# A change to a kernel

A Trainium2 kernel in raw Bass. Each change is traced through the code before it is run; then its result is given, and at the end why.

## The inputs

From the reference program:

~~~python
kernel_name = 'mk_adaln_d2_jaxref_r8_0104d7'
~~~

The reference program's inputs, by name, type and shape:

~~~text
L0_attn_x: float32 [8, 512, 128]
L0_attn_Wqkv: float32 [128, 384]
L0_attn_Wproj: float32 [128, 128]
L0_attn_bproj: float32 [128]
L0_attn_alpha: float32 [16]
L0_attn_beta: float32 [16]
L0_attn_gamma: float32 [16]
L0_attn_A: float32 [4, 16, 16]
L0_attn_Wphi1: float32 [4, 16, 8]
L0_attn_bphi1: float32 [4, 8]
L0_attn_Wphi2: float32 [4, 8, 2]
L0_attn_bphi2: float32 [4, 2]
L0_attn_Wpsi1: float32 [4, 16, 16]
L0_attn_bpsi1: float32 [4, 16]
L0_attn_ln_g: float32 [4, 16]
L0_attn_ln_b: float32 [4, 16]
L0_attn_Wpsi2: float32 [4, 16, 2]
L0_attn_bpsi2: float32 [4, 2]
L0_attn_mixing: float32 [4]
L0_attn_temp_scale: float32 []
L0_ffn_router_kernel_DE: float32 [128, 8]
L0_ffn_kernel_gating_EDF: float32 [8, 128, 256]
L0_ffn_kernel_up_EDF: float32 [8, 128, 256]
L0_ffn_kernel_down_EFD: float32 [8, 256, 128]
L0_c: float32 [8, 128]
L0_wmod: float32 [128, 768]
L1_attn_w_qkv: float32 [384, 128]
L1_attn_w_out: float32 [128, 128]
L1_attn_b_out: float32 [128]
L1_ffn_router_w: float32 [32, 128]
L1_ffn_router_bias: float32 [32]
L1_ffn_gate_w: float32 [32, 128, 128]
L1_ffn_up_w: float32 [32, 128, 128]
L1_ffn_down_w: float32 [32, 128, 128]
L1_ffn_sgate_w: float32 [512, 128]
L1_ffn_sup_w: float32 [512, 128]
L1_ffn_sdown_w: float32 [128, 512]
L1_c: float32 [8, 128]
L1_wmod: float32 [128, 768]
~~~

## The kernel

This version passes the check below. Parts that the changes do not touch are left out, as marked.

~~~python
from contextlib import ExitStack
import concourse.bass as bass
from concourse import mybir
F32 = mybir.dt.float32
F32R = mybir.dt.float32r
U32 = mybir.dt.uint32
ALU = mybir.AluOpType
ACT = mybir.ActivationFunctionType
AX = mybir.AxisListType
P = 128
NH = 16
HD = P // NH
HG = 4
NG = NH // HG
TOK = 512
NT = TOK // P
TEMPERATURE = 0.72
EPS = 1e-5
EXPERTS = [8, 32]
PER_EXPERT = [2, 1]
SHARED = [0, 4]
TOPK = [2, 4]
CHUNKS = [EXPERTS[l] * PER_EXPERT[l] + SHARED[l] for l in range(2)]
SHIFT_ROWS = 2
COPY0 = 8
M_SA, M_CA, M_GA, M_GAB, M_SB, M_CB, M_GB, M_PER = 0, 1, 2, 3, 4, 5, 6, 7
M_VAL = 14
# ... lines 28 to 43 stand in the diff
C_HEAD = 264
C_RQ, C_RK = 280, 296
C_RT = 312
C_BM = 440
C_IOTA = 504
C_SEL = 536
C_COLS = 568
# ... lines 51 to 55 left out
A_Q, A_K, A_V, A_O, A_COLS = 0, 512, 1024, 1152, 1280
def kernel_body(nc, xT, attw, alpha, beta, modw, consts, kaw, ffg, ffu, ffd0, ffg1, ffu1, ffd1,
                                 router0, router1, rbias, outT):
    NB = xT.shape[0]
    ctx = ExitStack()
    with ctx:
        def sb(name, shape, dt=F32):
# ... lines 63 to 75 stand in the diff
        rb = sb("rb", [P, EXPERTS[1]])
        MC = max(CHUNKS)
        whi = sb("whi", [P, 2, MC, P], F32R)
        wlo = sb("wlo", [P, 2, MC, P], F32R)
        wdn = sb("wdn", [P, MC, P])
        modb = sb("modb", [P, NB, M_COLS])
        mbn = sb("mbn", [P, 2])
# ... lines 83 to 86 left out
        msgn = sb("msgn", [P, 2, 2, NB])
        hsum = sb("hsum", [P, NB])
        kd = sb("kd", [P, 2, NB, NH])
        xn = sb("xn", [P, TOK])
        xa = sb("xa", [P, TOK])
        xe = sb("xe", [P, TOK])
        xc = sb("xc", [P, TOK])
        sq = sb("sq", [P, TOK])
# ... lines 95 to 101 stand in the diff
        pr = sb("pr", [P, P_TILES, TOK])
        stage = pr[:, :, :].rearrange("p a c -> p (a c)")
        alph = stage[:, 3 * TOK:4 * TOK]
        kw = xa[:, 0:K_COLS]
        kt = stage[:, 4 * TOK:4 * TOK + 14 * P].rearrange("p (a b) -> p a b", b=P)
        qst = sb("qst", [P, 3, TOK], F32R)
        kst = sb("kst", [P, 2, TOK])
        hit = sb("hit", [P, 2, TOK], F32R)
        kz = sb("kz", [P, KZ_SLOTS, HG, TOK], F32R)
        vx = sb("vx", [P, NT, NH, 32])
        mx = sb("mx", [P, NG, NT, HG])
# ... lines 113 to 122 left out
        r2 = sb("r2", [P, NT])
# ... lines 124 to 128 left out
        wd = sb("wd", [P, NT, P])
        c_in = sem("c_in")
        w_in = sem("w_in")
        g_in = sem("g_in")
# ... lines 133 to 135 left out
        pdve = sem("pdve")
        pact = sem("pact")
        ppe = sem("ppe")
        lmean = sem("lmean")
        lcent = sem("lcent")
        lsq = sem("lsq")
        lvar = sem("lvar")
        llog = sem("llog")
        lrs = sem("lrs")
        lnorm = sem("lnorm")
        lh = sem("lh")
        lsum = sem("lsum")
        scaled = sem("scaled")
        N_CONST = 9
        block = ctx.enter_context(nc.Block())
        PE_MOD, PE_QM, PE_QK, PE_P1, PE_AX, PE_PS, PE_MU, PE_VAR, PE_PH, PE_PSI, PE_KA = range(1, 12)
        ACT_SILU, ACT_ABS, ACT_PH1, ACT_VAR, ACT_RS, ACT_GELU = range(1, 7)
        D_HM, D_KD, D_QK, D_AX, D_PS, D_SQ, D_LNG, D_TERM, D_ALL = (
            PRE["hm"], PRE["kd"], PRE["qk"], PRE["ax"], PRE["psi"], PRE["sq"], PRE["lng"], PRE["term"], PRE["all"])
        def sems(l):
# ... lines 156 to 168 stand in the diff
        def pieces(l):
            return [(m, c0, min(PIECE, CHUNKS[l] - c0)) for m in range(2) for c0 in range(0, CHUNKS[l], PIECE)]
        def split_count(l, n):
            return l * len(pieces(0)) + n
        def staged(n):
            return ebuf[:, n % 4, :]
        srcx = [xT, x1T]
        dstx = [x1T, outT]
        STK = [("k", 0), ("q", 0), ("v", 0)] + [(w, t) for t in range(1, NG) for w in "kq"]
# ... lines 178 to 180 left out
        def at(b, per, k):
            reg, off = b
            return off * per + k if reg is None else reg * per + (off * per + k)
        def index(b):
            reg, off = b
            return off if reg is None else reg + off
        def is_batch(b, k):
            return b[0] is None and b[1] == k
# ... lines 189 to 294 stand in the diff
                    first = n == 0 and kind in ("k_mm", "k_hi", "k_lo", "q_mm", "q_hi", "q_lo", "v_mm", "v_copy")
                    if first or kind in N_KINDS:
                        ln, b = following
                    elif kind in X_KINDS:
                        ln, b = l, experts
                    else:
                        ln, b = l, attention
                    emit(ln, kind, n, b)
            phase(0, None, None, (0, (None, 0)))
            for l in range(2):
                phase(l, (None, 0), None, (l, (None, 1)), True)
                before(l, (None, 1))
                with eng.Fori(1, NB - 1) as i:
                    before(l, (i, 0))
                    phase(l, (i, 0), (i, -1), (l, (i, 1)))
                before(l, (None, NB - 1))
                phase(l, (None, NB - 1), (None, NB - 2), None)
                phase(l, None, (None, NB - 1), (1, (None, 0)) if l == 0 else None)
        @block.sync
        def _(sp):
            sp.dma_start(cst[:, :], consts).then_inc(c_in, 16)
            sp.dma_start(kw, kaw).then_inc(c_in, 16)
            for l in range(2):
                sp.dma_start(stage[:, l * 768:(l + 1) * 768], modw[l]).then_inc(c_in, 16)
            sp.dma_start(aw[:, :], attw[0]).then_inc(c_in, 16)
            sp.dma_start(alph, alpha.partition_broadcast(P)).then_inc(c_in, 16)
            sp.dma_start(bet[:, :], beta.partition_broadcast(P)).then_inc(c_in, 16)
            sp.dma_start(rw[0][:, :], router0).then_inc(c_in, 16)
            sp.dma_start(rw[1][:, :], router1).then_inc(c_in, 16)
            sp.dma_start(rb[:, :], rbias.partition_broadcast(P)).then_inc(w_in, 16)
            sp.dma_start(xn[:, :], xT[0, :, :]).then_inc(px_in, 16)
            with sp.Fori(1, NB) as i:
# ... lines 327 to 376 stand in the diff
            s0.then_inc(zero_p, 1)
            nc.gpsimd.memset(vx[:, :, :, :], 0.0).then_inc(zero_p, 1)
            pool.wait_ge(zero_p, 2)
# ... lines 380 to 402 stand in the diff
            pe.wait_ge(c_in, 16 * N_CONST)
            pe.wait_ge(pact, ACT_SILU)
            for l in range(2):
                for j in range(6):
                    last = mm(ps[:, 0, (l * 6 + j) * NB:(l * 6 + j + 1) * NB],
                              stage[:, l * 768 + j * P:l * 768 + (j + 1) * P], sc[:, l, :], start=True, stop=True)
            last.then_inc(ppe, 1)
            def moments(i):
                pe.wait_ge(px_in, i * 16 + 16)
                wait(pe, lcent, i)
                mm(ps[:, 6, :], ones, xn[:, :], start=True, stop=True).then_inc(lmean, 1)
                pe.wait_ge(lsq, i + 1)
                wait(pe, llog, i)
                mm(ps[:, 7, :], ones, sq[:, :], start=True, stop=True).then_inc(lvar, 1)
# ... lines 417 to 419 left out
            pe.wait_ge(pdve, D_HM)
# ... lines 421 to 423 left out
            for n, c in enumerate((C_RQ, C_RK)):
                last = mm(ps[0:16, 2, 0:P], cst[:, c:c + 16], kd[:, n, :, :].rearrange("p a b -> p (a b)"),
# ... lines 426 to 443 left out
            misc = [S[0]["cent0"], 0]
            def take(semaphore, value):
                wait(pe, *misc)
                misc[:] = [semaphore, value]
            def emit(l, kind, n, b):
                s = S[l]
                E, NCH = EXPERTS[l], CHUNKS[l]
                EC = E * PER_EXPERT[l]
# ... lines 452 to 460 left out
                elif kind in ("var0", "var1"):
# ... lines 462 to 464 left out
                    mm(m, ones, sq[:, :], start=True, stop=True).then_inc(s["mom" + k], 1)
                elif kind in ("k_mm", "q_mm"):
# ... lines 467 to 471 left out
                    mm(m, aw[:, c:c + P], h[:, :], start=True, stop=True).then_inc(s["stk_mm"], 1)
                elif kind == "v_mm":
                    take(s["stk_r"], at(b, 9, STK.index(("v", 0)) + 1))
                    for q in range(NT):
                        last = mm(m[:, q * P:(q + 1) * P], h[:, q * P:(q + 1) * P], aw[:, A_V:A_V + P],
                                  start=True, stop=True)
                    last.then_inc(s["stk_mm"], 1)
                elif kind == "score":
                    t, q, j = n // GT, n % GT // HG, n % HG
# ... lines 481 to 488 stand in the diff
                    take(s["sh_r"], at(b, 4, n + 1))
                    for q in range(NT):
                        last = nc.tensor.transpose(m[:, q * P:(q + 1) * P], shc[:, q, :], ident)
                    last.then_inc(s["sh_mm"], 1)
                elif kind == "turned":
                    t, k, j = n // GT, n % GT // HG, n % HG
                    if n % GT == 0:
                        pe.wait_ge(s["sh_q"], at(b, 4, t + 1))
                    wait(pe, s["p_r"] if l == 0 else s["y_p"], at(b, NS, n - 1))
                    mm(ps[:, B_ST + n % 2, :], kz[:, t % KZ_SLOTS, j, k * P:(k + 1) * P], qst[:, Q_SLOT[t], :],
                       start=True, stop=True).then_inc(s["st_mm"], 1)
                elif kind == "pv":
                    t, k = n // NT, n % NT
                    pe.wait_ge(s["p_r"], at(b, NS, 4 * n + 4) if l == 0 else at(b, NS // 2, 2 * n + 2))
                    if k == 0:
                        wait(pe, s["o_c"], at(b, 4, t))
                    if n == 0:
                        pe.wait_ge(s["stk_r"], at(b, 9, STK.index(("v", 0)) + 1))
                    for j in range(HG):
                        last = mm(ps[32 * j:32 * j + 32, B_PV, :], vx[:, k, HG * t + j, :],
                                  pr[:, (4 * n + j) % P_TILES, :], start=(k == 0), stop=(k == NT - 1))
                    last.then_inc(s["pv"], 1)
                elif kind == "sums_tr":
                    pe.wait_ge(s["o_c"], at(b, 4, n + 1))
                    take(s["o_n"], at(b, 4, n + 1))
                    for q in range(NT):
                        last = nc.tensor.transpose(m[:, q * P:(q + 1) * P], o[:, q * P:(q + 1) * P], ident)
                    last.then_inc(s["o_tr"], 1)
                elif kind == "a_tr":
                    pe.wait_ge(s["o_n"], at(b, 4, 4))
                    take(s["a_ev"], at(b, 1, 1))
                    for q in range(NT):
                        last = nc.tensor.transpose(m[:, q * P:(q + 1) * P], a[:, q, :], ident)
                    last.then_inc(s["a_tr"], 1)
                elif kind == "proj":
                    take(s["xa1"], at(b, 1, 1))
                    mm(m, aw[:, A_O:A_O + P], o[:, :], start=True, stop=True).then_inc(s["proj"], 1)
                elif kind == "route_mm":
                    pe.wait_ge(s["hr1"], at(b, 1, 1))
                    take(s["rt_d"], at(b, RT_N[l], 1))
                    for q in range(NT):
                        last = mm(m[:, q * E:(q + 1) * E], h1[:, q * P:(q + 1) * P], rw[l][:, :],
                                  start=True, stop=True)
                    last.then_inc(s["rt_mm"], 1)
                elif kind == "w_tr":
                    pe.wait_ge(s["w_c"], at(b, 1, 1))
                    take(s["w_r"], at(b, 1, 1))
                    for q in range(NT):
                        last = nc.tensor.transpose(m[:, q * P:(q + 1) * P], wd[:, q, :], ident)
                    last.then_inc(s["w_tr"], 1)
                elif kind in ("gate", "up"):
                    g = kind == "gate"
# ... lines 541 to 556 stand in the diff
                    mm(bank, whi[:, w, n, :], hhi[:, :], start=False, stop=True).then_inc(s["g_mm" if g else "u_mm"], 1)
                elif kind == "down":
                    pe.wait_ge(s["h_r"], at(b, NCH, n + 1))
# ... lines 560 to 566 stand in the diff
                    pe.wait_ge(g_in, 16 * (l + 1))
            pe.wait_ge(pdve, D_ALL)
            phases(pe, emit, before)
        @block.scalar
        def _(act):
            act.preload_act_table_set("silu_and_others")
# ... lines 573 to 576 left out
            for g in range(2):
                last = nc.scalar.activation(mabs[:, :, g, :],
                                            ps[:, 0, 0:12 * NB].rearrange("p (a b c) -> p a b c", a=2, b=6)[
                                                :, :, 2 + 3 * g, :], ACT.Abs)
            last.then_inc(pact, 1)
# ... lines 582 to 599 left out
            def emit(l, kind, n, b):
                s = S[l]
                E, NCH = EXPERTS[l], CHUNKS[l]
# ... lines 603 to 647 left out
                elif kind == "a_copy":
# ... lines 649 to 653 left out
                    else:
                        nc.scalar.activation(o[:, :], m, ACT.Copy).then_inc(s["a_ev"], 1)
                elif kind == "split":
                    w, c0, k = pieces(l)[n]
                    act.wait_ge(wstg[n % 4], 16 * (split_count(l, n) // 4) + 16)
                    nc.scalar.activation(whi[:, w, c0:c0 + k, :].rearrange("p a b -> p (a b)"), staged(n),
                                         ACT.Copy).then_inc(wsp, 1)
                elif kind == "h_hi":
                    act.wait_ge(s["norm1"], at(b, 1, 1))
                    act.wait_ge(s["mbxr"], at(b, 1, 1))
                    o0 = l * M_PER + M_SB
                    nc.scalar.activation(hhi[:, :], xc[:, :], ACT.Identity, scale=mbx[:, o0 + 1:o0 + 2],
                                         bias=mbx[:, o0:o0 + 1]).then_inc(s["hhir"], 1)
                elif kind == "route_exp" or (kind == "route_exp2" and l == 0):
                    act.wait_ge(s["rt_d"], at(b, RT_N[l], RT_EXP if kind == "route_exp" else RT_EXP2))
# ... lines 669 to 684 stand in the diff
                        nc.scalar.activation(v, v, ACT.Exp, scale=-1.0).then_inc(s["sil_r"], 1)
            act.wait_ge(pdve, D_ALL)
            phases(act, emit, lambda l, b: None)
        @block.vector
        def _(dve):
            ve = nc.vector
            count = [0]
            def link(ins, name=None):
                count[0] += 1
                ins.then_inc(pdve, 1)
                dve.wait_ge(pdve, count[0])
# ... lines 696 to 702 stand in the diff
            dve.wait_ge(pact, ACT_ABS)
            for l in range(2):
                mp = ps[:, 0, l * 6 * NB:(l + 1) * 6 * NB].rearrange("p (a b) -> p b a", a=6)
                for g in range(2):
                    o0 = l * M_PER + (M_SA if g == 0 else M_SB)
                    link(ve.tensor_copy(modb[:, :, o0], mp[:, :, 3 * g]))
                    link(ve.tensor_scalar(modb[:, :, o0 + 1], mp[:, :, 3 * g + 1], 1.0, None, ALU.add))
# ... lines 710 to 716 left out
            def normed(i):
                dve.wait_ge(lmean, i + 1)
                wait(dve, lh, 2 * i)
                ve.tensor_tensor(xc[:, :], xn[:, :], ps[:, 6, :], ALU.subtract).then_inc(lcent, 1)
# ... lines 721 to 734 left out
            link(ve.tensor_scalar(hsum[:, :], hsum[:, :], 1.0 / TOK, None, ALU.mult), "hm")
# ... lines 736 to 742 left out
            link(ve.tensor_copy(kt[0:16, 0, :], ps[0:16, 2, 0:P]), "qk")
            dve.wait_ge(ppe, PE_AX)
            link(ve.tensor_copy(kt[0:64, 1, :], ps[0:64, 4, 0:P]), "ax")
            dve.wait_ge(ppe, PE_PS)
            link(ve.tensor_scalar(kt[0:64, 2, :], ps[0:64, 5, 0:P], kw[0:64, K_BS1:K_BS1 + 1], None, ALU.add), "psi")
            dve.wait_ge(ppe, PE_MU)
            link(ve.tensor_tensor(kt[0:64, 3, :], kt[0:64, 2, :], ps[0:64, 4, 0:P], ALU.subtract))
            link(ve.tensor_tensor(kt[0:64, 4, :], kt[0:64, 3, :], kt[0:64, 3, :], ALU.mult), "sq")
# ... lines 751 to 771 left out
            def emit(l, kind, n, b):
                s = S[l]
                E, NCH = EXPERTS[l], CHUNKS[l]
                EC = E * PER_EXPERT[l]
                m = ps[:, B_MISC, :]
                def bc(t):
                    return t.unsqueeze(2).to_broadcast([P, NT, E])
                le, ee, re, me = lg[:, :, 0:E], ex[:, :, 0:E], rsc[:, :, 0:E], msk[:, :, 0:E]
                K = TOPK[l]
# ... lines 781 to 809 left out
                    ve.tensor_tensor(hlo[:, :], h1, hhi[:, :].bitcast(F32), ALU.subtract).then_inc(s["hlor"], 1)
                elif kind == "k_lo":
                    p = STK_K[n]
                    dve.wait_ge(s["stk_t"], at(b, 8, SPLITS.index(p) + 1))
                    wait(dve, s["kzr"], at(b, 16, 4 * n - 4))
                    ve.scalar_tensor_tensor(out=kst[:, n % 2, :], in0=m, scalar=cst[:, C_ONE2:C_ONE2 + 1],
                                            in1=hit[:, 0, :].bitcast(F32), op0=ALU.add, op1=ALU.subtract)\
                        .then_inc(s["stk_r"], 1)
                elif kind == "q_lo":
                    p = STK_Q[n]
                    dve.wait_ge(s["stk_t"], at(b, 8, SPLITS.index(p) + 1))
                    wait(dve, s["st_mm"], at(b, NS, GT if n == NG - 1 else 0))
                    ve.tensor_tensor(qst[:, Q_SLOT[n], :], m, hit[:, 1, :].bitcast(F32), ALU.subtract)\
                        .then_inc(s["stk_r"], 1)
                elif kind == "v_copy":
                    dve.wait_ge(s["stk_mm"], at(b, 9, STK.index(("v", 0)) + 1))
                    wait(dve, s["pv"], at(b, 16, 0))
                    ve.tensor_copy(vx[:, :, :, 0:HD], m.rearrange("p (a b c) -> p a b c", a=NT, b=NH))\
                        .then_inc(s["stk_r"], 1)
# ... lines 829 to 835 stand in the diff
                        bg = bet[:, HG * t:HG * t + HG].unsqueeze(1).to_broadcast([P, NT, HG])
                        if l == 0:
                            ve.tensor_tensor(mxb[:, :, :], mx[:, t, :, :], bg, ALU.add).then_inc(s["sh_b"], 1)
                        else:
                            ve.tensor_scalar(mxb[:, :, :], mx[:, t, :, :], 1.0, None, ALU.add).then_inc(s["sh_b"], 1)
                        dve.wait_ge(s["sh_b"], at(b, 4, t + 1))
                        wait(dve, s["sh_mm"], at(b, 4, t))
                        for r in range(SHIFT_ROWS):
                            if l == 0:
                                last = ve.tensor_tensor(cols[:, :, :, r], bg, mxb[:, :, :], ALU.subtract)
                            else:
                                last = ve.tensor_scalar(cols[:, :, :, r], mxb[:, :, :], -1.0, None, ALU.mult)
                        last.then_inc(s["sh_c"], 1)
                elif kind == "shift_lo":
                    dve.wait_ge(s["sh_t"], at(b, 4, n + 1))
                    ve.tensor_tensor(shr[:, :], m, shr[:, :].bitcast(F32), ALU.subtract).then_inc(s["sh_r"], 1)
                elif kind == "cubic":
                    dve.wait_ge(s["sq_p"], at(b, NS, n + 1))
# ... lines 854 to 879 left out
                elif kind == "split":
                    w, c0, k = pieces(l)[n]
# ... lines 882 to 900 left out
                elif kind == "route3":
                    dve.nop(nofuse=True)
                    for q in range(NT):
                        last = ve.max(top[:, q, :], rsc[:, q, 0:E])
                    rt(s, l, b, 7, last)
                    dve.nop(nofuse=True)
                    for q in range(NT):
                        last = ve.max_index(topi[:, q, :], top[:, q, :], rsc[:, q, 0:E])
                    rt(s, l, b, 8, last)
                    rt(s, l, b, 9, ve.tensor_copy(topf[:, :, :], topi[:, :, :]))
                elif kind == "route4":
                    iota = cst[:, C_IOTA:C_IOTA + E]
                    for q in range(NT):
                        last = ve.tensor_tensor(eq[:, q, 0:E, 0:K], iota.unsqueeze(2).to_broadcast([P, E, K]),
# ... lines 915 to 921 left out
                elif kind == "route5":
                    if l == 0:
                        dve.wait_ge(s["rt_e"], at(b, 2, 2))
                        rt(s, l, b, 13, ve.tensor_tensor(re, ee, me, ALU.mult))
                    rt(s, l, b, 14 - l, ve.tensor_reduce(r1[:, :], re, AX.X, ALU.add))
                    if l == 0:
                        rt(s, l, b, 15, ve.tensor_scalar(r1[:, :], r1[:, :], 2.0, None, ALU.mult))
# ... lines 929 to 959 stand in the diff
                    ve.scalar_tensor_tensor(out=xe[:, :], in0=ps[:, B_ACC, :], scalar=mbx[:, g0:g0 + 1],
                                            in1=xe[:, :], op0=ALU.mult, op1=ALU.add).then_inc(s["xf"], 1)
            phases(dve, emit, lambda l, b: None)
# ... lines 963 to 969 stand in the diff
    z["xT"] = x.transpose(0, 2, 1)
    def stack(w):
        s = np.zeros((P, NG, HG, 32), np.float32)
        v = w.reshape(P, NG, HG, HD)
        for r in range(3):
            s[:, :, :, COPY0 + HD * r:COPY0 + HD * (r + 1)] = v
# ... lines 976 to 1058 left out
~~~

## The check

Each version is built for the chip and then run in the instruction-level simulator with its race detector on. The run must end, and the outputs must be finite and agree with the reference within bounds. A version can fail by a data race, a semaphore race, a deadlock, NaN or inf, wrong values, a read of memory that it has not written, or a refusal by the build. The simulator fills memory that was never written with NaN and refuses most reads of bytes that still belong to an earlier tile.

## Change 1, to the kernel above

~~~diff
--- before.py
+++ after.py
@@ -28,16 +28,66 @@
 M_COLS = 16
 GT = NT * HG
 NS = NG * GT
-TLAG = GT + 6
-PV_LAG = [2, 3]
+TLAG = [22, 22]
+PV_LAG = [2, 4]
+AFTER = [1, 1]
 P_TILES = 8
 KZ_SLOTS = 3
 Q_SLOT = [0, 1, 2, 0]
 CHUNK_STEP = [4, 2]
-CHUNK0 = 16
-LAST_SLOT = 97
+CHUNK0 = [18, 18]
+LAGS = [{"spread": 0, "gate": 0, "silu": 1, "weigh": 1, "up": 2, "hidden": 3, "down": 5},
+        {"spread": 0, "gate": 0, "silu": 1, "weigh": 1, "up": 2, "hidden": 3, "down": 4}]
+HEAD = [{"mean1": 0,
+         "centre1": 1,
+         "var1": 4,
+         "rstd1": 5,
+         "norm1": 6,
+         "h_hi": 7,
+         "h_lo": 8,
+         "route_mm": 10,
+         "route1": 11,
+         "route_exp": 12,
+         "route2": 12,
+         "route3": 13,
+         "route4": 14,
+         "route_exp2": 15,
+         "route5": 15,
+         "w_tr": 16,
+         "w_hi": 17},
+        {"mean1": 0,
+         "centre1": 1,
+         "var1": 4,
+         "rstd1": 5,
+         "norm1": 6,
+         "h_hi": 7,
+         "h_lo": 8,
+         "route_mm": 10,
+         "route1": 11,
+         "route_exp": 12,
+         "route2": 12,
+         "route3": 13,
+         "route4": 14,
+         "route_exp2": 15,
+         "route5": 15,
+         "w_tr": 16,
+         "w_hi": 17}]
+NEXT = [{"mean0": 68, "centre0": 69, "var0": 72, "rstd0": 73, "norm0": 75},
+        {"mean0": 68, "centre0": 69, "var0": 72, "rstd0": 73, "norm0": 75}]
+ORDER = [["load_attention", "load_next", "k_hi", "q_hi", "shift_hi", "sums", "a_copy", "w_hi", "cubic",
+          "score", "turned", "recip", "split", "hidden", "silu", "weigh", "gate", "up", "down", "pv",
+          "k_lo", "q_lo", "shift_lo", "heads", "v_copy", "centre0", "centre1", "rstd0", "norm0", "rstd1",
+          "norm1", "h_hi", "h_lo", "route1", "route_exp", "route2", "route3", "route4", "route_exp2",
+          "route5", "result", "add", "spread", "k_mm", "q_mm", "v_mm", "shift_tr", "sums_tr", "a_tr",
+          "proj", "mean0", "var0", "mean1", "var1", "route_mm", "w_tr"],
+         ["load_attention", "load_next", "k_hi", "q_hi", "shift_hi", "sums", "a_copy", "w_hi", "cubic",
+          "score", "turned", "recip", "split", "hidden", "silu", "weigh", "gate", "up", "down", "pv",
+          "k_lo", "q_lo", "shift_lo", "heads", "v_copy", "centre0", "centre1", "rstd0", "norm0", "rstd1",
+          "norm1", "h_hi", "h_lo", "route1", "route_exp", "route2", "route3", "route4", "route_exp2",
+          "route5", "result", "add", "spread", "k_mm", "q_mm", "v_mm", "shift_tr", "sums_tr", "a_tr",
+          "proj", "mean0", "var0", "mean1", "var1", "route_mm", "w_tr"]]
 X_KINDS = ("mean1", "centre1", "var1", "rstd1", "norm1", "h_hi", "h_lo", "route_mm", "route1", "route2", "route3",
-           "route4", "route5", "route_exp", "route_exp2", "w_tr", "w_hi", "w_lo", "gate", "silu", "up", "hidden",
+           "route4", "route5", "route_exp", "route_exp2", "w_tr", "w_hi", "spread", "gate", "silu", "weigh", "up", "hidden",
            "down", "result")
 C_ID, C_ONES = 0, 128
 C_LOQ, C_LOK, C_LOS, C_LOW, C_ONE2 = 256, 257, 258, 259, 260
@@ -63,13 +113,15 @@
             return ctx.enter_context(nc.sbuf_tensor(name, shape, dt))
         def sem(name):
             return ctx.enter_context(nc.semaphore(name))
+        w_rows = nc.dram_tensor("w_rows", [2, NB, max(EXPERTS), TOK], F32, kind="Internal").ap()
         x1T = nc.dram_tensor("x1T", [NB, P, TOK], F32, kind="Internal").ap()
         ps = ctx.enter_context(nc.psum_tensor("ps", [P, 8, TOK], F32))
-        B_S, B_ST, B_PV, B_MISC, B_G, B_U, B_ACC = 0, 1, 3, 4, 5, 6, 7
+        B_S = [[0, 1], [0]]
+        B_ST, B_PV, B_MISC, B_ACC = 2, 4, 5, 7
+        B_G, B_U = [6, 1], [6, 6]
         cst = sb("cst", [P, C_COLS])
         ident = cst[:, C_ID:C_ID + P]
         ones = cst[:, C_ONES:C_ONES + P]
-        selr = sb("selr", [P, 32], F32R)
         aw = sb("aw", [P, A_COLS])
         bet = sb("bet", [P, NH])
         rw = [sb(f"rw{l}", [P, EXPERTS[l]]) for l in range(2)]
@@ -95,7 +147,8 @@
         h = sb("h", [P, TOK])
         hhi = sb("hhi", [P, TOK], F32R)
         hlo = sb("hlo", [P, TOK], F32R)
-        wst = sb("wst", [P, TOK], F32R)
+        wt = sb("wt", [32, TOK])
+        wbr = sb("wbr", [P, 2, TOK])
         ebuf = sb("ebuf", [P, 4, TOK])
         sil, hid = ebuf[:, 0:2, :], ebuf[:, 2:4, :]
         h1 = ebuf[:, 3, :]
@@ -156,13 +209,14 @@
             names = ("xn_in xa_in x_out mbnr mbar mbxr mom0 cent0 sqd0 logv0 rstd0 norm0 hr0 "
                      "mom1 cent1 sqd1 logv1 rstd1 norm1 hr1 stk_mm stk_t stk_r kzr s_mm s_red "
                      "sh_b sh_c sh_mm sh_t sh_r sh_q st_mm p_r pv o_c o_tr o_rc o_n a_tr a_ev proj xa1 xa2 "
-                     "hhir hlor rt_mm rt_d rt_e w_c w_tr w_t w_r wb g_mm u_mm sil_r a_r t_r h_r dn xf").split()
+                     "hhir hlor rt_mm rt_d rt_e w_c w_tr w_r w_out g_mm u_mm sil_r a_r t_r h_r dn xf").split()
             if l == 1:
                 names += ["sq_p", "y_p", "ln_p", "e_r", "l_r"]
             return {n: sem(f"{n}{l}") for n in names}
         S = [sems(0), sems(1)]
         wsp = sem("wsp")
         wspd = sem("wspd")
+        wb_in = [sem(f"wb_in{n}") for n in range(2)]
         wstg = [sem(f"wstg{n}") for n in range(4)]
         ffw = [(ffg, ffu, ffd0), (ffg1, ffu1, ffd1)]
         PIECE = 4
@@ -189,106 +243,55 @@
         def wait(eng, semaphore, value):
             if not isinstance(value, int) or value > 0:
                 eng.wait_ge(semaphore, value)
+        def stacked(t, w, slot):
+            return [(slot, w + "_mm", t), (slot + 1, w + "_hi", t), (slot + 1, w + "_lo", t)]
         def slots(l, attention, experts, following, weights):
             EC, NCH, STEP = EXPERTS[l] * PER_EXPERT[l], CHUNKS[l], CHUNK_STEP[l]
-            for g in range(LAST_SLOT + 1):
-                chunk = {lag: (g - CHUNK0 - lag) // STEP for lag in range(4)
-                         if experts and g >= CHUNK0 + lag and (g - CHUNK0 - lag) % STEP == 0
-                         and (g - CHUNK0 - lag) // STEP < NCH}
-                u = g - TLAG
-                if attention:
-                    for t in range(NG):
-                        if t >= 1 and g == GT * t - 9:
-                            yield "k_hi", t
-                        if t >= 1 and g == GT * t - 7:
-                            yield "q_hi", t
-                        if g == GT * t + 19:
-                            yield "shift_hi", t
-                        if g == GT * t + 40 + l:
-                            yield "sums", t
-                    if g == 95:
-                        yield "a_copy", 0
-                if following and g in (87, 89):
-                    yield "k_hi" if g == 87 else "q_hi", 0
-                if experts and g == 17:
-                    yield "w_hi", 0
-                if attention:
-                    if l == 1 and 1 <= u <= NS:
-                        yield "cubic", u - 1
-                    if g < NS:
-                        yield "score", g
-                    if 0 <= u < NS:
-                        yield "turned", u
-                    if l == 1 and u >= 3 and u % 2 and (u - 3) // 2 < NS // 2:
-                        yield "recip", (u - 3) // 2
-                if weights and g >= 3 and (g - 3) % 4 == 0 and (g - 3) // 4 < len(pieces(l)):
-                    yield "split", (g - 3) // 4
-                if 2 in chunk:
-                    yield "hidden", chunk[2]
-                if 3 in chunk:
-                    yield "down", chunk[3]
-                if 1 in chunk:
-                    yield "silu", chunk[1]
-                if 0 in chunk:
-                    yield "gate", chunk[0]
-                v = u - 5 - l
-                if attention and v >= 0 and v % 4 == 0 and v // 4 < NG * NT:
-                    yield "pv", v // 4
-                if attention:
-                    for t in range(NG):
-                        if t >= 1 and g == GT * t - 9:
-                            yield "k_lo", t
-                        if t >= 1 and g == GT * t - 7:
-                            yield "q_lo", t
-                        if g == GT * t + 19:
-                            yield "shift_lo", t
-                        if g == GT * t + 43:
-                            yield "heads", t
-                if following:
-                    if g == 69:
-                        yield "centre0", 0
-                    if g == 73:
-                        yield "rstd0", 0
-                    if g == 75:
-                        yield "norm0", 0
-                    if g in (87, 89):
-                        yield "k_lo" if g == 87 else "q_lo", 0
-                    if g == 93:
-                        yield "v_copy", 0
-                if experts:
-                    for slot, kind in ((1, "centre1"), (5, "rstd1"), (6, "norm1"), (7, "h_hi"), (8, "h_lo"),
-                                       (11, "route1"), (12, "route_exp"), (12, "route2"), (13, "route3"),
-                                       (14, "route4"), (15, "route_exp2"), (15, "route5"), (17, "w_lo"),
-                                       (CHUNK0 + STEP * (NCH - 1) + 5, "result")):
-                        if g == slot:
-                            yield kind, 0
-                if attention and g == 97:
-                    yield "add", 0
-                if attention:
-                    for t in range(NG):
-                        if t >= 1 and g == GT * t - 10:
-                            yield "k_mm", t
-                        if t >= 1 and g == GT * t - 8:
-                            yield "q_mm", t
-                        if g == GT * t + 18:
-                            yield "shift_tr", t
-                        if g == GT * t + 42:
-                            yield "sums_tr", t
-                    if g == 94:
-                        yield "a_tr", 0
-                    if g == 96:
-                        yield "proj", 0
-                if following:
-                    for slot, kind in ((68, "mean0"), (72, "var0"), (86, "k_mm"), (88, "q_mm"), (92, "v_mm")):
-                        if g == slot:
-                            yield kind, 0
-                if experts:
-                    for slot, kind in ((0, "mean1"), (4, "var1"), (10, "route_mm"), (16, "w_tr")):
-                        if g == slot:
-                            yield kind, 0
-                if 1 in chunk:
-                    yield "up", chunk[1]
-        N_KINDS = ("mean0", "centre0", "var0", "rstd0", "norm0")
+            pv0 = TLAG[l] + PV_LAG[l] + HG - 1
+            end = AFTER[l] + pv0 + 4 * (NG * NT - 1)
+            once = []
+            if attention:
+                once += [(0, "load_attention", 0)]
+                for t in range(NG):
+                    if t >= 1:
+                        once += stacked(t, "k", GT * t - 10) + stacked(t, "q", GT * t - 8)
+                    once += [(GT * t + 18, "shift_tr", t), (GT * t + 19, "shift_hi", t), (GT * t + 19, "shift_lo", t)]
+                    s = pv0 + GT * t + 4 * (NT - 1) + AFTER[l]
+                    s2 = s + (s + 1) % 2 + 1
+                    once += [(s, "sums", t), (s2, "sums_tr", t), (s2 + 1, "heads", t)]
+                e = end + end % 2 + 4
+                once += [(e, "a_tr", 0), (e + 1, "a_copy", 0), (e + 2, "proj", 0), (e + 3, "add", 0)]
+            if following:
+                k0 = TLAG[l] + NS
+                once += [(40 if attention or experts else 0, "load_next", 0)]
+                once += [(slot, kind, 0) for kind, slot in NEXT[l].items()]
+                once += stacked(0, "k", k0) + stacked(0, "q", k0 + 2) + [(end + end % 2 + 8, "v_mm", 0), (end + end % 2 + 9, "v_copy", 0)]
+            if experts:
+                once += [(slot, kind, 0) for kind, slot in HEAD[l].items()]
+                once += [
+                         (CHUNK0[l] + STEP * (NCH - 1) + LAGS[l]["down"] + 2, "result", 0)]
+                for c in range(NCH):
+                    for kind, lag in LAGS[l].items():
+                        if kind == "spread":
+                            if c < EC and c % PER_EXPERT[l] == 0:
+                                once += [(CHUNK0[l] + STEP * c + lag, kind, c // PER_EXPERT[l])]
+                        elif kind != "weigh" or c < EC:
+                            once += [(CHUNK0[l] + STEP * c + lag, kind, c)]
+            if attention:
+                for n in range(NS):
+                    once += [(n, "score", n), (TLAG[l] + n, "turned", n)]
+                    if l == 1:
+                        once += [(TLAG[l] + n + 1, "cubic", n)]
+                        if n % 2:
+                            once += [(TLAG[l] + n + 2, "recip", n // 2)]
+                for n in range(NG * NT):
+                    once += [(pv0 + 4 * n, "pv", n)]
+            if weights:
+                once += [(3 + 4 * n, "split", n) for n in range(len(pieces(l)))]
+            once.sort(key=lambda e: (e[0], ORDER[l].index(e[1]), e[2]))
+            for _, kind, n in once:
+                yield kind, n
+        N_KINDS = ("load_next", "mean0", "centre0", "var0", "rstd0", "norm0")
         def phases(eng, emit, before):
             def phase(l, attention, experts, following, weights=False):
                 for kind, n in slots(l, attention, experts, following, weights):
@@ -327,50 +330,67 @@
                 sp.wait_ge(lcent, i)
                 sp.dma_start(xn[:, :], xT[i, :, :]).then_inc(px_in, 16)
             sp.wait_ge(lcent, NB)
+            def route(l, b):
+                sp.wait_ge(S[l]["w_r"], at(b, 1, 1))
+                sp.nop(nofuse=True)
+                sp.dma_start(w_rows[l, index(b), 0:EXPERTS[l], :], wt[0:EXPERTS[l], :]).then_inc(S[l]["w_out"], 16)
+                sp.wait_ge(S[l]["w_out"], at(b, 16, 16))
+                sp.nop(nofuse=True)
+            def spread(l, b, e):
+                if e >= 2:
+                    sp.wait_ge(S[l]["t_r"], at(b, EXPERTS[l] * PER_EXPERT[l], (e - 1) * PER_EXPERT[l]))
+                    sp.nop(nofuse=True)
+                sp.dma_start(wbr[:, e % 2, :], w_rows[l, index(b), e, :].partition_broadcast(P))                    .then_inc(wb_in[e % 2], 16)
             def load_next(l, b):
                 wait(sp, S[l]["cent0"], at(b, 1, 0))
+                sp.nop(nofuse=True)
                 if l == 1:
                     sp.wait_ge(S[0]["x_out"], at(b, 16, 16))
+                    sp.nop(nofuse=True)
                     sp.wait_ge(S[0]["cent0"], NB)
                 sp.dma_start(xn[:, :], srcx[l][index(b), :, :]).then_inc(S[l]["xn_in"], 16)
             def load_attention(l, b):
                 wait(sp, S[l]["xa1"], at(b, 1, 0))
+                sp.nop(nofuse=True)
                 if l == 1:
                     sp.wait_ge(S[0]["x_out"], at(b, 16, 16))
+                    sp.nop(nofuse=True)
                     sp.wait_ge(S[0]["xa1"], NB)
                 sp.dma_start(xa[:, :], srcx[l][index(b), :, :]).then_inc(S[l]["xa_in"], 16)
             def store(l, b):
                 sp.wait_ge(S[l]["xf"], at(b, 1, 1))
+                sp.nop(nofuse=True)
                 sp.dma_start(dstx[l][index(b), :, :], xe[:, :]).then_inc(S[l]["x_out"], 16)
-            load_next(0, (None, 0))
-            for l in range(2):
-                s = S[l]
-                if l == 0:
-                    sp.wait_ge(pdve, D_ALL)
-                load_attention(l, (None, 0))
-                load_next(l, (None, 1))
-                if l == 1:
-                    sp.wait_ge(S[0]["dn"], NB * CHUNKS[0])
-                    sp.wait_ge(S[0]["h_r"], NB * CHUNKS[0])
-                for n, (m, c0, k) in enumerate(pieces(l)):
+            def emit(l, kind, n, b):
+                if kind == "load_next":
+                    load_next(l, b)
+                elif kind == "load_attention":
+                    if l == 0 and is_batch(b, 0):
+                        sp.wait_ge(pdve, D_ALL)
+                    load_attention(l, b)
+                elif kind == "w_hi":
+                    route(l, b)
+                elif kind == "spread":
+                    spread(l, b, n)
+                elif kind == "result":
+                    store(l, b)
+                elif kind == "split":
+                    if n == 0:
+                        if l == 1:
+                            sp.wait_ge(S[0]["dn"], NB * CHUNKS[0])
+                            sp.wait_ge(S[0]["h_r"], NB * CHUNKS[0])
+                        sp.dma_start(wdn[:, 0:CHUNKS[l], :].rearrange("p a b -> p (a b)"), ffw[l][2])                            .then_inc(g_in, 16)
+                    w, c0, k = pieces(l)[n]
                     if n >= 4:
                         sp.wait_ge(wsp, split_count(l, n - 3))
                         sp.wait_ge(wspd, split_count(l, n - 3))
-                    sp.dma_start(staged(n), ffw[l][m][:, c0 * P:(c0 + k) * P]).then_inc(wstg[n % 4], 16)
-                    if n == 3:
-                        sp.dma_start(wdn[:, 0:CHUNKS[l], :].rearrange("p a b -> p (a b)"), ffw[l][2]).then_inc(g_in, 16)
-                with sp.Fori(1, NB - 1) as i:
-                    load_attention(l, (i, 0))
-                    load_next(l, (i, 1))
-                    store(l, (i, -1))
-                load_attention(l, (None, NB - 1))
-                store(l, (None, NB - 2))
-                if l == 0:
-                    sp.wait_ge(s["proj"], NB)
+                    sp.dma_start(staged(n), ffw[l][w][:, c0 * P:(c0 + k) * P]).then_inc(wstg[n % 4], 16)
+                elif kind == "add" and l == 0 and is_batch(b, NB - 1):
+                    sp.wait_ge(S[0]["proj"], NB)
                     sp.dma_start(aw[:, :], attw[1]).then_inc(w_in, 16)
-                    load_next(1, (None, 0))
-                store(l, (None, NB - 1))
-                sp.wait_ge(s["x_out"], NB * 16)
+            phases(sp, emit, lambda l, b: None)
+            for l in range(2):
+                sp.wait_ge(S[l]["x_out"], NB * 16)
         @block.gpsimd
         def _(pool):
             s0 = nc.gpsimd.memset(kz[:, :, :, :].bitcast(F32).rearrange("p a b c -> p (a b c)"), 0.0)
@@ -380,23 +400,43 @@
             nc.gpsimd.memset(vx[:, :, :, HD:HD + 1], 1.0).then_inc(ones_set, 1)
             nc.gpsimd.memset(shc[:, :, :], 0.0).then_inc(ones_set, 1)
             nc.gpsimd.memset(wd[:, :, :], 0.0).then_inc(ones_set, 1)
+            full = [None, 0]
+            quad = [None, 0]
+            def after(last):
+                if last[0] is not None:
+                    pool.wait_ge(*last)
+                    last[0] = None
             def emit(l, kind, n, b):
                 s = S[l]
                 if kind == "k_lo":
-                    wait(pool, s["sh_q"], at(b, 4, max(n - 1, 0)))
+                    after(full)
                     pool.wait_ge(s["stk_r"], at(b, 9, STK_K[n] + 1))
                     wait(pool, s["st_mm"], at(b, NS, GT if n == KZ_SLOTS else 0))
                     pool.nop(nofuse=True)
                     for j in range(HG):
                         q = slice(32 * j, 32 * j + 32)
                         nc.gpsimd.tensor_copy(kz[q, n % KZ_SLOTS, j, :], kst[q, n % 2, :]).then_inc(s["kzr"], 1)
+                    quad[:] = [s["kzr"], at(b, 16, 4 * n + 4)]
                 elif kind == "shift_lo":
-                    pool.wait_ge(s["kzr"], at(b, 16, 4 * min(n + 2, NG)))
+                    after(quad)
                     pool.wait_ge(s["sh_r"], at(b, 4, n + 1))
                     q = Q_SLOT[n]
                     nc.gpsimd.tensor_tensor(qst[:, q, :], qst[:, q, :].bitcast(F32), shr[:, :].bitcast(F32),
                                             ALU.add).then_inc(s["sh_q"], 1)
-            phases(pool, emit, lambda l, b: None)
+                    full[:] = [s["sh_q"], at(b, 4, n + 1)]
+                elif kind == "weigh":
+                    EC = EXPERTS[l] * PER_EXPERT[l]
+                    after(quad)
+                    pool.wait_ge(s["a_r"], at(b, CHUNKS[l], n + 1))
+                    e = n // PER_EXPERT[l]
+                    pool.wait_ge(wb_in[e % 2], at(b, 8 * EXPERTS[l], 8 * NB * EXPERTS[0] * l + 16 * (e // 2) + 16))
+                    v = sil[:, n % 2, :]
+                    nc.gpsimd.tensor_tensor(v, v, wbr[:, e % 2, :], ALU.mult).then_inc(s["t_r"], 1)
+                    full[:] = [s["t_r"], at(b, EC, n + 1)]
+            def before(l, b):
+                full[0] = None
+                quad[:] = [S[l]["kzr"], at(b, 16, 4)]
+            phases(pool, emit, before)
         @block.tensor
         def _(pe):
             mm = nc.tensor.matmul
@@ -481,8 +521,8 @@
                     if n % GT == 0:
                         pe.wait_ge(s["kzr"], at(b, 16, 4 * t + 4))
                         pe.wait_ge(s["stk_r"], at(b, 9, STK_Q[t] + 1))
-                    wait(pe, s["s_red"], at(b, NS, n))
-                    mm(ps[:, B_S, :], qst[:, Q_SLOT[t], q * P:(q + 1) * P], kz[:, t % KZ_SLOTS, j, :],
+                    wait(pe, s["s_red"], at(b, NS, n + 1 - len(B_S[l])))
+                    mm(ps[:, B_S[l][n % len(B_S[l])], :], qst[:, Q_SLOT[t], q * P:(q + 1) * P], kz[:, t % KZ_SLOTS, j, :],
                        start=True, stop=True).then_inc(s["s_mm"], 1)
                 elif kind == "shift_tr":
                     pe.wait_ge(s["sh_c"], at(b, 4, n + 1))
@@ -541,16 +581,11 @@
                     if g and n == 0:
                         pe.wait_ge(s["hhir"], at(b, 1, 1))
                         pe.wait_ge(s["hlor"], at(b, 1, 1))
-                    if not g and n < EC:
-                        if n == 0:
-                            pe.wait_ge(s["w_r"], at(b, 1, 1))
-                        take(s["t_r"], at(b, EC, n + 1))
-                        e = n // PER_EXPERT[l]
-                        mm(m, selr[:, e:e + 1].to_broadcast([P, P]), wst[:, :], start=True, stop=True)\
-                            .then_inc(s["wb"], 1)
-                    if n >= 1:
-                        pe.wait_ge(s["a_r" if g else "h_r"], at(b, NCH, n))
-                    bank = ps[:, B_G if g else B_U, :]
+                    if l == 0 and not g:
+                        pe.wait_ge(s["a_r"], at(b, NCH, n + 1))
+                    elif n >= 1:
+                        pe.wait_ge(s["a_r" if l == 1 and g else "h_r"], at(b, NCH, n))
+                    bank = ps[:, B_G[l] if g else B_U[l], :]
                     w = 0 if g else 1
                     mm(bank, wlo[:, w, n, :], hhi[:, :], start=True, stop=False)
                     mm(bank, whi[:, w, n, :], hlo[:, :], start=False, stop=False)
@@ -560,7 +595,7 @@
                     mm(ps[:, B_ACC, :], wdn[:, n, :], hid[:, n % 2, :], start=(n == 0), stop=(n == NCH - 1))\
                         .then_inc(s["dn"], 1)
             def before(l, b):
-                misc[:] = [S[l]["xa1"], at(b, 1, 0)]
+                misc[:] = [S[l]["stk_r"], at(b, 9, STK.index(("v", 0)) + 1)]
                 if is_batch(b, 1):
                     pe.wait_ge(wsp, split_count(l, len(pieces(l))))
                     pe.wait_ge(wspd, split_count(l, len(pieces(l))))
@@ -669,16 +704,16 @@
                     nc.scalar.activation(ex[:, :, 0:E], lg[:, :, 0:E], ACT.Exp).then_inc(s["rt_e"], 1)
                 elif kind == "w_hi":
                     act.wait_ge(s["w_tr"], at(b, 1, 1))
-                    nc.scalar.activation(wst[:, :], m, ACT.Copy, scale=cst[:, C_LOW:C_LOW + 1]).then_inc(s["w_t"], 1)
+                    nc.scalar.activation(wt[:, :], m[0:32, :], ACT.Copy).then_inc(s["w_r"], 1)
                 elif kind == "gate":
                     act.wait_ge(s["g_mm"], at(b, NCH, n + 1))
                     if n >= 2:
                         act.wait_ge(s["h_r"], at(b, NCH, n - 1))
                     v = sil[:, n % 2, :]
                     if l == 0:
-                        nc.scalar.activation(v, ps[:, B_G, :], ACT.Tanh, scale=0.5).then_inc(s["sil_r"], 1)
+                        nc.scalar.activation(v, ps[:, B_G[l], :], ACT.Tanh, scale=0.5).then_inc(s["sil_r"], 1)
                     else:
-                        nc.scalar.activation(v, ps[:, B_G, :], ACT.Exp, scale=-1.0).then_inc(s["e_r"], 1)
+                        nc.scalar.activation(v, ps[:, B_G[l], :], ACT.Exp, scale=-1.0).then_inc(s["e_r"], 1)
                         act.wait_ge(s["e_r"], at(b, NCH, n + 1))
                         nc.scalar.activation(v, v, ACT.Ln, bias=1.0).then_inc(s["l_r"], 1)
                         act.wait_ge(s["l_r"], at(b, NCH, n + 1))
@@ -696,7 +731,6 @@
                 if name:
                     assert PRE[name] == count[0], (name, count[0])
             dve.wait_ge(c_in, 16 * N_CONST)
-            link(ve.tensor_copy(selr[:, :], cst[:, C_SEL:C_SEL + 32]))
             link(ve.scalar_tensor_tensor(out=aw[:, A_Q:A_Q + 512], in0=aw[:, A_Q:A_Q + 512],
                                          scalar=float(HD) ** -0.5 / TEMPERATURE, in1=alph,
                                          op0=ALU.mult, op1=ALU.mult))
@@ -829,7 +863,7 @@
                 elif kind == "score":
                     t, q, j = n // GT, n % GT // HG, n % HG
                     dve.wait_ge(s["s_mm"], at(b, NS, n + 1))
-                    ve.tensor_reduce(mx[:, t, q, j:j + 1], ps[:, B_S, :], AX.X, ALU.max).then_inc(s["s_red"], 1)
+                    ve.tensor_reduce(mx[:, t, q, j:j + 1], ps[:, B_S[l][n % len(B_S[l])], :], AX.X, ALU.max).then_inc(s["s_red"], 1)
                     if n % GT == GT - 1:
                         dve.wait_ge(s["s_red"], at(b, NS, n + 1))
                         cols = shc[:, :, :].rearrange("p a (j r) -> p a j r", r=32)[:, :, :, 0:SHIFT_ROWS]
@@ -929,31 +963,25 @@
                     else:
                         rt(s, l, b, 14, ve.tensor_scalar(r1[:, :], r1[:, :], 1e-12, None, ALU.max))
                     rt(s, l, b, RT_N[l], ve.reciprocal(r2[:, :], r1[:, :]))
-                    for r in range(2):
-                        last = ve.tensor_tensor(wd[:, :, 32 * r:32 * r + E], re, bc(r2[:, :]), ALU.mult)
-                    last.then_inc(s["w_c"], 1)
-                elif kind == "w_lo":
-                    dve.wait_ge(s["w_t"], at(b, 1, 1))
-                    ve.tensor_tensor(wst[:, :], m, wst[:, :].bitcast(F32), ALU.subtract).then_inc(s["w_r"], 1)
+                    ve.tensor_tensor(wd[:, :, 0:E], re, bc(r2[:, :]), ALU.mult).then_inc(s["w_c"], 1)
                 elif kind == "silu":
                     dve.wait_ge(s["sil_r"], at(b, NCH, n + 1))
                     v = sil[:, n % 2, :]
                     if l == 0:
-                        ve.scalar_tensor_tensor(out=v, in0=v, scalar=1.0, in1=ps[:, B_G, :], op0=ALU.add,
+                        ve.scalar_tensor_tensor(out=v, in0=v, scalar=1.0, in1=ps[:, B_G[l], :], op0=ALU.add,
                                                 op1=ALU.mult).then_inc(s["a_r"], 1)
                     else:
-                        ve.tensor_tensor(v, v, ps[:, B_G, :], ALU.mult).then_inc(s["a_r"], 1)
+                        ve.tensor_tensor(v, v, ps[:, B_G[l], :], ALU.mult).then_inc(s["a_r"], 1)
                 elif kind == "hidden":
                     v = sil[:, n % 2, :]
-                    dve.wait_ge(s["a_r"], at(b, NCH, n + 1))
                     if n < EC:
-                        dve.wait_ge(s["wb"], at(b, EC, n + 1))
-                        ve.tensor_tensor(v, v, m, ALU.mult).then_inc(s["t_r"], 1)
                         dve.wait_ge(s["t_r"], at(b, EC, n + 1))
+                    else:
+                        dve.wait_ge(s["a_r"], at(b, NCH, n + 1))
                     dve.wait_ge(s["u_mm"], at(b, NCH, n + 1))
                     if n >= 2:
                         dve.wait_ge(s["dn"], at(b, NCH, n - 1))
-                    ve.tensor_tensor(hid[:, n % 2, :], v, ps[:, B_U, :], ALU.mult).then_inc(s["h_r"], 1)
+                    ve.tensor_tensor(hid[:, n % 2, :], v, ps[:, B_U[l], :], ALU.mult).then_inc(s["h_r"], 1)
                 elif kind == "result":
                     dve.wait_ge(s["dn"], at(b, NCH, NCH))
                     g0 = l * M_PER + M_GB
@@ -963,7 +991,7 @@
 RT_N = [16, 15]
 RT_EXP = 3
 RT_EXP2 = 12
-PRE = {"hm": 25, "kd": 27, "qk": 28, "ax": 29, "psi": 30, "sq": 32, "lng": 34, "term": 37, "all": 40}
+PRE = {"hm": 24, "kd": 26, "qk": 27, "ax": 28, "psi": 29, "sq": 31, "lng": 33, "term": 36, "all": 39}
 def layouts(np, d):
     z = {}
     x = d["L0_attn_x"]
~~~

### Trace

1. Hunks in order.
- Constants: the schedule becomes tables (TLAG, PV_LAG, AFTER, CHUNK0, LAGS, HEAD, NEXT, ORDER).
- Buffers: `w_rows` (DRAM), `wt` and `wbr` replace `selr` and `wst`. `B_S`, `B_G` and `B_U` become per-layer.
- Semaphores: `w_out` and `wb_in[0..1]` arrive; `w_t` and `wb` go.
- `slots` builds a list and sorts it.
- SP runs through `phases`, with `route` and `spread` added.
- Pool gains `weigh` and the pending waits `full` and `quad`.
- PE: score banks, gate/up waits, and the initial `misc`.
- ACT: `w_hi` writes `wt`.
- DVE: one `link`, `w_lo` and the in-line weighting go.
- PRE drops by one.

2. Schedule tables. Is every kind in ORDER? The kinds from `once`, HEAD, NEXT, LAGS and `stacked` all appear, and `w_lo` appears nowhere. `spread` and `weigh` are in X_KINDS and `load_next` is in N_KINDS, so each gets the right batch. One `link` is removed and every PRE value falls by one, so the assert on `count[0]` holds.

3. PSUM banks. Layer 0 uses S 0/1, ST 2/3, PV 4, MISC 5, G and U both 6, ACC 7. Layer 1 uses S 0, G 1, U 6.
- Score in layer 0 waits `s_red` for n-1, so reduce n-2 has left bank n%2. At batch 0, n=0 the value is -1 and `wait` skips it. In layer 1 the wait is n, which suits one bank.

4. Shared bank 6 in layer 0. Can `up` overwrite gate data still being read? `up` n waits `a_r` n+1, and silu n, the last reader, follows ACT's tanh through `sil_r`. Gate n waits `h_r` n, so hidden n-1 has read the up result. Gate 0 of the next batch has no such wait, but PE has passed `down` 15's `pe.wait_ge(s["h_r"], at(b, NCH, n + 1))`. In layer 1, gate n waits `a_r` n (bank 1) and up n waits `h_r` n (bank 6). Both are covered.

5. Order of the chunk chain. Layer 0, chunk c from 18+4c: gate +0, silu and weigh +1, up +2, hidden +3, down +5. Gate c+1 at +4 needs hidden c at +3. Hidden n needs down n-2, at 18+4n-3, which is earlier. Layer 1, step 2: gate c+1 at 20+2c needs silu c at 19+2c; up c at 20+2c needs hidden c-1 at 19+2c; down c at 22+2c follows hidden c at 21+2c. ACT's gate c needs hidden c-2, at 17+2c. Every wait points back in the common order, with no cycle.

6. The MISC bank and the new `misc`. Layer 0 writers sit at 0, 4, 6, 8, 10, 16, 18, 22, 24, 34, 38, 40, 42, 50, 58, 66, 68, 72, 74, 86, 88, 90, 92, 94 and 96, each read one slot later. The last is `v_mm` at 96 (end 88 + 8), after proj at 94. Layer 1 has sums_tr at 44, 60, 76, 92, a_tr 94, proj 96, v_mm 98. No two coincide. `before` naming `stk_r` at 9b+3 is the `v_copy` of batch b, the true last reader before that phase. Phases without `before` continue the real static value.

7. `spread` and `wbr`. Slot e%2 last held expert e-2. The wait `t_r` ≥ (e-1)*PER_EXPERT covers its last chunk: layer 0, e=2 needs 2, chunks 0 and 1. In layer 1, e=31 needs 30, experts 0 to 29.
- The counter: layer 0 adds 4·16 = 64 = 8·8 per batch and slot; layer 1 adds 256 = 8·32 after base 64·NB. The last expert waits 16·15+16 = 256. At most one transfer per semaphore is in flight, as the Trainium skill's DMA page requires for a count of 16 to mean landed data.
- Do e=0 and 1 of the next batch overwrite live rows? SP has already waited `xf` for the prior batch's result, whose chain runs through `dn`, `h_r` and `t_r`.

8. `wt` and `w_rows`. ACT writes `wt` rows 0–31 from `m[0:32, :]`; the columns of `wd` beyond E are memset zeros. SP waits `w_r`, stores, then waits the full `w_out` before any spread. The next ACT write of `wt` follows PE's next `w_tr`, which follows `h_r`, `t_r`, `wb_in`, and so that `w_out`. Rows differ by layer and batch.

9. Waits removed with `w_lo`. Could DVE rewrite `wd` while PE still transposes it? DVE's hidden waits `u_mm` from matmuls issued after `w_tr`, and the skill's tensor page says matmuls complete in program order. Hidden drops `a_r` for n<EC, but `t_r` comes from a weigh that waited `a_r`.

10. Pool ordering. The GPSIMD page warns that successive Pool instructions do not synchronise the cores. `k_lo` calls `after(full)`; `shift_lo` and `weigh` call `after(quad)`. Weigh after weigh stays in the same partitions. At a loop edge `full` is reset, but the following `k_lo` at slot 87 already consumed it (last weigh 79 or 81). `before` restores `quad` to `kzr` 16b+4, the count that `k_lo` produced. `sil` is rewritten by ACT only after `h_r` n-1.

11. SP merged into the phases. `wdn` and the staging wait for all layer 0 `dn` and `h_r`. Split n≥4 waits both readers of piece n-4. `load_attention` 0 waits D_ALL before `xa` and staging are overwritten. `aw` reloads after `proj` reaches NB, in a phase with no following batch. `load_next` at 40 precedes mean0 at 68. Stores at 85 and 94 precede `add` at 95 and 97, whose own waits are left out.

12. PV timing. In layer 1 pv m runs at 29+4m; the tile it frees is rewritten by turned at 30+4m or later, and recip for its tiles is at 27+4m. `sums` at 42+16t follows the last pv at 41+16t, and the next head's pv at 45+16t waits `o_c`.

13. Space and operands. Growth is 2048+4096-2048-128 = 3968 bytes per partition. Several allocations are left out, so the total cannot be formed. Weigh has SBUF operands only; silu and hidden each read one PSUM input.

14. Forecast. No fault was found. The riskiest new access is the broadcast into `wbr`, closed by the `t_r` wait in `spread` and the `wb_in` wait in `weigh`. What remains is the unseen space total and the builder's handling of many register-indexed DMAs on SP. A pass is expected.

Verdict before the run: it passes the check (chance of passing: 77 in 100).

### Result

The version passed the check.

## Why change 1 passed

A near version failed with a data race:

~~~text
PsumBankConflict: PSUM bank conflict (core 0): DVE READ(ps) and the earlier PE WRITE(ps) both use PSUM bank 5, partitions 0-31, and nothing orders them: the earlier instruction is PE instruction #293 and engine DVE is only synchronized with PE instructions through #291.
Prior Instruction I-2180 :  PE Matmult wait:S[xa10]>=R[PE_PE_phases_fori_2157_i_snap_2160] out=[dt.float32@ps_set+2560:[[4096, 128], [1, 512]]] in=[dt.float32@xe_set:[[512, 128], [1, 512]], dt.float32@cst_set+128:[[568, 128], [1, 128]]] start_tensor_calc=True stop_tensor_calc=True tile_size=(128, 128) tile_position=(0, 0)  update:S[mom10]++1
[cut]
~~~

From that version to this one (the hunks that bear on the fault; 4 others are left out):

~~~diff
--- before.py
+++ after.py
@@ -548,5 +596,5 @@
                         .then_inc(s["dn"], 1)
             def before(l, b):
-                misc[:] = [S[l]["xa1"], at(b, 1, 0)]
+                misc[:] = [S[l]["stk_r"], at(b, 9, STK.index(("v", 0)) + 1)]
                 if is_batch(b, 1):
                     pe.wait_ge(wsp, split_count(l, len(pieces(l))))
~~~

The riskiest point is the handover of PSUM bank 5 (`B_MISC`) from one batch's phase to the next. The new schedule puts `v_mm` at slot 96 in layer 0, after `proj` at 94, so the last reader of the bank in a phase is the following batch's `v_copy`. The next phase's first write to it is `mean1` at slot 0. `take` makes that matmul wait on `misc`, which `before` now sets to `[S[l]["stk_r"], at(b, 9, STK.index(("v", 0)) + 1)]`, that is 9b+3, the increment of that `v_copy`.

The near version set `misc` to `[S[l]["xa1"], at(b, 1, 0)]`, which covers only `add` after `proj`. Its message shows this: I-2180 waits `S[xa10]`, writes `ps_set+2560` (5 × 512) and updates `mom10`, so it is `mean1`, and a DVE read of bank 5 is unordered with it. The message does not name the reader; it is likely `v_copy`, with DVE synchronized through #291 (likely the last `v_mm` matmul) and the write at #293.

The deciding rule is the checker's in the message: two engines on one bank need an order. The Trainium skill's PSUM page states the same hazard per bank and quadrant. The near version on a chip is not run.

The trace in hindsight. Step 6 decided it: it recounted the bank 5 slots and found `stk_r` at 9b+3 to be "the true last reader". The near version's message supports that reading.

Step 10 is loose in one phrase: "rewritten by ACT only after `h_r` n-1". ACT issues that wait under `if n >= 2`; for n = 0 and 1 the order comes through `g_mm` and PE's earlier `h_r` waits.

Steps 11 and 13 rested partly on left-out lines, as they said. The pass settles the space total and the build of SP's register-indexed DMAs.

To carry over. When a schedule change moves the last use of a shared PSUM bank within a loop body, check that the wait carried into the next iteration names the new last reader's semaphore and count, not the old one's.
